# A change to a kernel

A Trainium2 kernel in raw Bass. Each change is traced through the code before it is run; then its result is given, and at the end why.

## The inputs

From the reference program:

~~~python
kernel_name = 'mk_xattn_ffn_d2_seqx_r4_804a04'
~~~

The reference program's inputs, by name, type and shape:

~~~text
x: float32 [4, 512, 256]
ctx_1024: float32 [4, 512, 256]
mask_Bx16xSxS2_ff0: float32 [4, 16, 512, 512]
L0_xattn_W_q: float32 [256, 512]
L0_xattn_W_k: float32 [256, 512]
L0_xattn_W_v: float32 [256, 256]
L0_xattn_W_o: float32 [256, 256]
L0_xattn_lambda_q1: float32 [16, 16]
L0_xattn_lambda_k1: float32 [16, 16]
L0_xattn_lambda_q2: float32 [16, 16]
L0_xattn_lambda_k2: float32 [16, 16]
L0_xattn_rms_scale: float32 [16]
L0_ffn_router_W: float32 [256, 8]
L0_ffn_router_b: float32 [8]
L0_ffn_W1: float32 [8, 256, 1024]
L0_ffn_b1: float32 [8, 1024]
L0_ffn_W2: float32 [8, 1024, 256]
L0_ffn_b2: float32 [8, 256]
L1_xattn_ln_l_w: float32 [256]
L1_xattn_ln_l_b: float32 [256]
L1_xattn_ln_c_w: float32 [256]
L1_xattn_ln_c_b: float32 [256]
L1_xattn_Wq: float32 [256, 1024]
L1_xattn_Wkv: float32 [256, 2048]
L1_xattn_Wo: float32 [1024, 256]
L1_xattn_bo: float32 [256]
L1_ffn_w1: float32 [1024, 256]
L1_ffn_conv_w: float32 [1024, 1, 3]
L1_ffn_conv_b: float32 [1024]
L1_ffn_w2: float32 [256, 1024]
~~~

## The kernel

This version passes the check below. Parts that the changes do not touch are left out, as marked.

~~~python
from contextlib import ExitStack
import numpy as np
import concourse.bass as bass
from concourse import mybir
F32 = mybir.dt.float32
BF16 = mybir.dt.bfloat16
I32 = mybir.dt.int32
ALU = mybir.AluOpType
ACT = mybir.ActivationFunctionType
AX = mybir.AxisListType
P = 128
BATCH, SEQ, DIM = 4, 512, 256
TOK_TILES = SEQ // P
ALL_TILES = BATCH * TOK_TILES
DK = DIM // P
# ... lines 16 to 42 left out
    def done(self, instruction):
        instruction.then_inc(self.sem, 1)
        self.n += 1
        return self.n
    def wait(self, n=None):
        n = self.n if n is None else n
        at = self.base + n
        self.eng.wait_ge(self.sem, at if self.turn is None else self.turn * self.per_turn + at)
def flat(ap):
    return ap.rearrange("p a n -> p (a n)")
def diff_attention(nc, ctx_outer, T, A):
    with ExitStack() as ctx:
        def sb(name, shape, dt=F32):
            return ctx.enter_context(nc.sbuf_tensor("a_" + name, shape, dt))
        def sem(name):
            return ctx_outer.enter_context(nc.semaphore("a_" + name))
        psum = [ctx.enter_context(nc.psum_tensor(f"a_bank{i}", [P, 512], F32)) for i in range(8)]
        score_ps, turn_ps, value_ps, job_ps = psum[0:4], psum[4:6], psum[6], psum[7]
        x_res, ident = T["x_res"], T["ident"]
        HALF = TOK_TILES // 2
        SCALE = 1.0 / float(np.sqrt(DH))
        PARTS = 3
        wq = sb("wq", [P, DK, FEATS])
        wk = sb("wk", [P, DK, FEATS])
        wv = sb("wv", [P, DK, DIM])
        wo = sb("wo", [P, DK, DIM])
# ... lines 69 to 84 left out
        oT = sb("oT", [P, DK, SEQ])
# ... lines 86 to 94 left out
        moments = sb("moments", [P, ALL_TILES, 2])
# ... lines 96 to 105 left out
        S = {n: sem(n) for n in names}
# ... lines 107 to 124 left out
        def planned(u, first, last, delay=0):
# ... lines 126 to 147 left out
        with nc.Block() as block:
# ... lines 149 to 322 left out
            def _(act):
# ... lines 324 to 338 left out
                def root(batches):
                    act.activation(rstd[:, 0, batches], moments[:, batches, 1], ACT.Sqrt, bias=T["eps"][:, :]).then_inc(S["act_setup"], 1)
# ... lines 341 to 383 left out
            def _(dve):
# ... lines 385 to 411 left out
                def split(i, c, bank=job_ps):
                    dve.wait_ge(S["part1"], c * 8 + i + 1)
                    if not (isinstance(c, int) and c == 0 and i < 1):
                        dve.wait_ge(S["part3"], c * 8 + i)
                    dve.scalar_tensor_tensor(out=rest[:, :], in0=bank[:, :], scalar=SCALE if i % 2 else 1.0,
                                             in1=part[:, i % 2, 0, :], op0=ALU.mult, op1=ALU.subtract).then_inc(S["rest_ready"], 1)
# ... lines 418 to 485 left out
                def add_out(i, c):
                    dve.wait_ge(S["wo_mm"], c * 2 + i + 1)
                    xq = flat(xv[:, one(c), i * 2 * DIM:(i + 1) * 2 * DIM])
# ... lines 489 to 551 left out
def layernorm_all(dve, own, sem_stats, sem_std, std_at, x_res, stats, moments, rstd, out, sem_batch=None):
# ... lines 553 to 567 left out
def experts(nc, ctx_outer, T, A):
    with ExitStack() as ctx:
        def sb(name, shape, dt=F32):
            return ctx.enter_context(nc.sbuf_tensor("b_" + name, shape, dt))
        def sem(name):
            return ctx_outer.enter_context(nc.semaphore("b_" + name))
        psum = [ctx.enter_context(nc.psum_tensor(f"b_bank{i}", [P, 512], F32)) for i in range(8)]
        x_res, ident = T["x_res"], T["ident"]
        stats = sb("stats", [P, ALL_TILES, 6])
        moments = sb("moments", [P, ALL_TILES, 2])
# ... lines 578 to 588 left out
        before = sb("before", [P, P], BF16)
# ... lines 590 to 620 left out
        S = {n: sem(n) for n in names}
        EB, NTILE = EXPERTS, ALL_TILES
        with nc.Block() as block:
# ... lines 624 to 669 left out
            def _(pe):
# ... lines 671 to 704 left out
                with pe.Fori(0, SLOT_TILES // 2) as i:
# ... lines 706 to 713 left out
                    def down(r):
                        pe.wait_ge(S["relu_act"], 2 * i + r + 1)
                        pe.wait_ge(S["relu_dve"], 2 * i + r + 1)
                        pe.wait_ge(S["all_w2_in"], 16 * EXPERTS)
                        for f in range(FF_TILES):
                            mm = pe.matmul(psum[6 + r][:, 0:DIM], hiddenT[:, r, f, :], flat(w2_all[:, bass.ds(experts_now[r] * FF_TILES + f, 1), :]),
                                           start=f == 0, stop=f == FF_TILES - 1)
                        mm.then_inc(S["y_mm"], 1)
# ... lines 722 to 762 left out
            def _(dve):
# ... lines 764 to 789 left out
                at, step = 0, 1
                while step < NTILE:
                    dve.tensor_copy(cum[:, 1 - at, 0:step, :], cum[:, at, 0:step, :])
                    do(dve.tensor_tensor(cum[:, 1 - at, step:, :], cum[:, at, step:, :], cum[:, at, 0:NTILE - step, :], ALU.add))
                    at, step = 1 - at, 2 * step
# ... lines 795 to 798 left out
                here, step = 1, 1
                while step < EB:
                    dve.tensor_copy(need[:, 3 - here, 0:step], need[:, here, 0:step])
                    do(dve.tensor_tensor(need[:, 3 - here, step:], need[:, here, step:], need[:, here, 0:EB - step], ALU.add))
                    here, step = 3 - here, 2 * step
# ... lines 804 to 855 left out
HD = 64
INNER = HEADS * HD
PAIRS = HEADS // 2
CLIP = 11.0
HID = 1024
HID_TILES = HID // P
ROUND = 1.5 * 2.0 ** 23
QMAX = 127.0
HALF_PAIRS = PAIRS // 2
def cross_attention_and_ffn(nc, ctx_outer, T, A, out):
    with ExitStack() as ctx:
        def sb(name, shape, dt=F32):
            return ctx.enter_context(nc.sbuf_tensor("c_" + name, shape, dt))
        def sem(name):
            return ctx_outer.enter_context(nc.semaphore("c_" + name))
        score_ps = ctx.enter_context(nc.psum_tensor("c_scores", [P, 4, 512], F32))
        value_ps = ctx.enter_context(nc.psum_tensor("c_values", [P, 2, 512], F32))
        sum_ps = ctx.enter_context(nc.psum_tensor("c_sums", [P, 512], F32))
        bank = ctx.enter_context(nc.psum_tensor("d_bank", [P, 512], F32))
        x_res, ident = T["x_res"], T["ident"]
        SCALE = HD ** -0.5
        QUARTER = SEQ // TOK_TILES
        wq = sb("wq", [P, DK, INNER])
        wkv = sb("wkv", [P, DK, 2 * INNER])
        wo = sb("wo", [P, PAIRS, DIM])
        bo = sb("bo", [P, DIM])
        ln_col = sb("ln_col", [P, 4, DK])
        stats = sb("stats", [P, ALL_TILES, 6])
        moments, rstd = T["moments"], T["rstd"]
        now = sb("now", [P, 2, 12])
        rows = sb("rows", [P, TOK_TILES, DIM])
        rowsT = sb("rowsT", [P, DK, SEQ])
        qT = sb("qT", [P, PAIRS, SEQ])
        oT = qT
# ... lines 890 to 893 left out
        key_sum = sb("key_sum", [P, 2, 2, SEQ])
# ... lines 895 to 898 left out
        w1T = sb("w1T", [P, DK, HID], BF16)
        w2T = sb("w2T", [P, HID_TILES, DIM], BF16)
        ones = sb("ones", [P, P])
        taps = sb("taps", [P, 4, HID_TILES])
# ... lines 903 to 907 left out
        d_rstd = sb("d_rstd", [P, 2, TOK_TILES])
        tok = sb("tok", [P, 4, TOK_TILES])
        tok2 = sb("tok2", [P, 4, TOK_TILES])
# ... lines 911 to 922 stand in the diff
            return act_h[:, f // 2, :].bitcast(BF16)[:, (f % 2) * SEQ:(f % 2 + 1) * SEQ]
# ... lines 924 to 934 stand in the diff
        ACT_JOBS, DVE_JOBS, N_JOBS = copied("a", len(JOBS)), copied("d", len(JOBS)), len(JOBS)
        EARLY = range(len(EARLY_JOBS))
        LATE = range(len(EARLY_JOBS), N_JOBS)
        STEPS = PAIRS * TOK_TILES
# ... lines 939 to 950 stand in the diff
            return bass.ds(b, 1)
        def over_batches(eng, body):
# ... lines 953 to 956 left out
        with nc.Block() as block:
# ... lines 958 to 996 left out
                sp.wait_ge(T["stored"], 16 * BATCH)
            @block.gpsimd
# ... lines 999 to 1006 stand in the diff
                s.then_inc(S["ones_ready"], 1)
                for t in range(ALL_TILES):
# ... lines 1009 to 1024 stand in the diff
                    pool.tensor_tensor(xb, xb, bo[:, :].rearrange("p (a n) -> p a n", a=1).broadcast_to([P, TOK_TILES, DIM]), ALU.add).then_inc(S["bo_added"], 1)
                    for p in range(PAIRS):
                        acc = key_sum[:, p % 2, :, :]
                        for k in range(1, TOK_TILES):
                            if k > 1:
                                own.wait()
                            elif not (first and p < 2):
                                pool.wait_ge(S["sums"], b * PAIRS + p - 1)
                            pool.wait_ge(S["exp"], b * STEPS + p * TOK_TILES + k + 1)
                            begin = prob[:, p % 2, 0, :, :] if k == 1 else acc
                            s = pool.tensor_tensor(acc, begin, prob[:, p % 2, k, :, :], ALU.add)
# ... lines 1036 to 1049 stand in the diff
                def job(b, first, j):
                    kind, f, _ = JOBS[j]
                    to = score_ps[:, j % 4, :]
                    upto = max(j - 3, {"ctx": 0, "k": 2, "v": 2, "lat": 0, "q": JOB_AT["lat", 1] + 1}[kind])
# ... lines 1054 to 1062 left out
                        pe.wait_ge(S["lat_ready"], b + 1)
                    if kind in ("lat", "ctx"):
                        for q in range(TOK_TILES):
# ... lines 1066 to 1072 stand in the diff
                    else:
                        t, half = f // 2, f % 2
                        for k in range(DK):
# ... lines 1076 to 1096 left out
                def key_sums(b, first, g):
                    pe.wait_ge(S["summed"], b * PAIRS + g + 1)
                    if g % HALF_PAIRS == 0 and not (first and g == 0):
                        pe.wait_ge(S["recip_ready"], b * 2 + g // HALF_PAIRS)
                    for m in range(2):
# ... lines 1102 to 1115 stand in the diff
                        pe.transpose(bank[:, j * HID_TILES:(j + 1) * HID_TILES], tap_rows[:, j, :], ident[0:HID_TILES, 0:HID_TILES])
                    pe.wait_ge(S["w_summed"], 4)
                    pe.matmul(bank[:, P:P + 4], ones[:, :], w_sum[:, :], start=True, stop=True).then_inc(S["bank_written"], 1)
                def turn_weight(n):
                    i, a, c = turned_weight(n)
                    pe.wait_ge(S["tern_ready"], 1 if i else 2)
                    pe.wait_ge(S["bank_read"], n + 1)
                    for r in range(4):
                        f = 4 * c + r
# ... lines 1125 to 1147 stand in the diff
                    for q in range(TOK_TILES):
                        mm = pe.transpose(bank[:, q * P:(q + 1) * P], top[:, 0, q * P:(q + 1) * P], ident[:, :])
                    mm.then_inc(S["bank_written"], 1)
                def down(b, half):
                    if half == 0:
                        pe.wait_ge(S["hq_ready"], b * HID_TILES)
                    pe.wait_ge(S["bank_read"], use(b, Y + half))
                    for t in range(2):
                        q = 2 * half + t
                        for f in range(HID_TILES):
                            mm = pe.matmul(bank[:, t * DIM:(t + 1) * DIM], hq(f)[:, q * P:(q + 1) * P], w2T[:, f, :],
                                           start=f == 0, stop=f == HID_TILES - 1)
                    mm.then_inc(S["bank_written"], 1)
# ... lines 1161 to 1165 left out
                def body(b, first, last):
# ... lines 1167 to 1173 left out
                    pe.wait_ge(S["pro_dve"], (b + 1) * DVE_JOBS)
                    for p in range(PAIRS + 1):
                        for k in range(0, TOK_TILES, 2):
# ... lines 1177 to 1183 stand in the diff
                                values(b, first, p - 1, k + 1)
                            if p == HALF_PAIRS + 2 and k == 0:
                                key_sums(b, first, HALF_PAIRS)
                        if p and p != HALF_PAIRS + 1:
                            key_sums(b, first, p - 1)
                    if not last:
                        for j in EARLY:
# ... lines 1191 to 1193 left out
                            if first and j in WEIGHT_AFTER:
                                turn_weight(WEIGHT_AFTER[j])
                            if not first and j == TOP_AFTER:
# ... lines 1197 to 1208 stand in the diff
                for k in range(DK):
                    turn_xq(BATCH, k)
# ... lines 1211 to 1216 stand in the diff
                down(BATCH, 1)
            @block.scalar
            def _(act):
                def root(i, src):
                    act.wait_ge(S["stats_ready"], i + 1)
                    act.activation(rstd[:, i, 0, :], src, ACT.Sqrt, bias=T["eps"][:, :]).then_inc(S["std_ready"], 1)
                act.wait_ge(S["ln_in"], 64 * DK)
                def copy_job(b, j):
                    kind, f, engines = JOBS[j]
                    from_bank = score_ps[:, j % 4, :]
# ... lines 1227 to 1232 stand in the diff
                        s = act.copy(v[:, f // 2, (f % 2) * 512:(f % 2 + 1) * 512], from_bank)
                    s.then_inc(S["pro_act"], 1)
                def evict(b, g):
                    act.wait_ge(S["values"], b * STEPS + (g + 1) * TOK_TILES)
                    act.copy(oT[:, g, :], value_ps[:, g % 2, :]).then_inc(S["evicted"], 1)
                def copy_weight(n):
# ... lines 1239 to 1244 left out
                    s.then_inc(S["bank_read"], 1)
                def token_root(b):
                    act.wait_ge(S["d_stats_ready"], b)
# ... lines 1248 to 1274 stand in the diff
                        act.activation(flat(side[:, :, :]), w_raw[:, i, c * 1024:(c + 1) * 1024], ACT.Abs, accum_out=w_sum[:, 2 * i + c:2 * i + c + 1]
                                       ).then_inc(S["w_summed"], 1)
                        act.wait_ge(S["w_summed"], 2 * i + c + 1)
                def body(b, first, last):
# ... lines 1279 to 1282 left out
                    for p in range(PAIRS):
                        for k in range(TOK_TILES):
                            n = p * TOK_TILES + k
                            act.wait_ge(S["clipped"], b * STEPS + n + 1)
                            tile = prob[:, p % 2, k, :, :]
# ... lines 1288 to 1295 stand in the diff
                    else:
                        for f in range(HID_TILES - 1):
                            silu(b, f)
# ... lines 1299 to 1302 left out
                    for j in [] if last else EARLY:
                        if j == 2 and not first:
                            silu(b, HID_TILES - 1)
# ... lines 1306 to 1325 stand in the diff
                def do(instruction):
                    own.done(instruction)
                    own.wait()
# ... lines 1329 to 1359 left out
                do(dve.tensor_tensor(moments[:, 1, :, 0], moments[:, 0, :, 1], rstd[:, 0, 1, :], ALU.mult))
                dve.tensor_tensor(moments[:, 1, :, 1], moments[:, 1, :, 0], rstd[:, 0, 1, :], ALU.mult).then_inc(S["stats_ready"], 1)
                dve.wait_ge(S["std_ready"], 2)
# ... lines 1363 to 1378 stand in the diff
                        if k == 0:
                            dve.wait_ge(S["summed"], b * PAIRS + p - 1)
                    dve.wait_ge(S["scores"], b * STEPS + p * TOK_TILES + k + 1)
                    dve.tensor_scalar(prob[:, p % 2, k, :, :], score_ps[:, 2 * (k % 2):2 * (k % 2) + 2, :], -CLIP, CLIP, ALU.max, ALU.min
                                      ).then_inc(S["clipped"], 1)
# ... lines 1384 to 1392 left out
                def normalise(b, g):
                    if g % HALF_PAIRS == 0:
                        dve.wait_ge(S["recip_in"], (b * 2 + g // HALF_PAIRS + 1) * 32)
                    dve.wait_ge(S["evicted"], b * PAIRS + g + 1)
                    dve.tensor_tensor(oT[:, g, :], oT[:, g, :], recip_b[:, g % HALF_PAIRS, :], ALU.mult).then_inc(S["normed"], 1)
                def add_out(b):
                    dve.wait_ge(S["bo_added"], b + 1)
                    for h in range(2):
                        dve.wait_ge(S["wo_mm"], 2 * b + h + 1)
                        xq = flat(xv[:, one(b), h * 512:(h + 1) * 512])
                        dve.tensor_tensor(xq, value_ps[:, h, :], xq, ALU.add).then_inc(S["wo_added"], 1)
                def weights_ternary():
# ... lines 1405 to 1408 left out
                    dve.tensor_scalar(taps[:, 0:3, :].rearrange("p j f -> p (j f)"), bank[:, 0:3 * HID_TILES], w_inv[:, 0:1], None, ALU.mult
                                      ).then_inc(S["bank_read"], 1)
                    do(dve.reciprocal(w_scale[:, :], w_inv[:, :]))
                    for i in (1, 0):
                        do(dve.tensor_scalar(w_raw[:, i, :], w_raw[:, i, :], w_scale[:, i:i + 1], ROUND, ALU.mult, ALU.add))
# ... lines 1414 to 1420 stand in the diff
                def tokens_moments(b):
                    for q in range(TOK_TILES):
                        s = dve.bn_aggr(d_moments[:, q, :], d_stats[:, q, :])
                    s.then_inc(S["d_stats_ready"], 1)
                def tokens_normalise(b):
                    dve.wait_ge(S["d_std_ready"], b)
                    do(dve.reciprocal(d_rstd[:, 1, :], d_rstd[:, 0, :]))
                    for q in range(TOK_TILES):
                        s = dve.tensor_scalar(z[:, q, :], flat(xv[:, one(b - 1), q * DIM:(q + 1) * DIM]),
                                              d_moments[:, q, 0:1], d_rstd[:, 1, q:q + 1], ALU.subtract, ALU.mult)
                    do(s)
                    do(dve.tensor_reduce(tok[:, 0, :], z[:, :, :], AX.X, ALU.max, apply_absolute_value=True))
                def tokens_scale(b):
                    do(dve.tensor_scalar(tok[:, 0, :], tok[:, 0, :], 1e-5, None, ALU.max))
                    own.done(dve.tensor_scalar(tok[:, 3, :], tok[:, 0, :], 1.0 / QMAX, None, ALU.mult))
                    do(dve.reciprocal(tok[:, 1, :], tok[:, 0, :]))
                    do(dve.tensor_scalar(tok[:, 2, :], tok[:, 1, :], QMAX, None, ALU.mult))
                def tokens_round(b):
                    for q in range(TOK_TILES):
                        s = dve.tensor_scalar(z[:, q, :], z[:, q, :], tok[:, 2, q:q + 1], ROUND, ALU.mult, ALU.add)
                    do(s)
                    dve.tensor_scalar(z[:, :, :], z[:, :, :], ROUND, None, ALU.subtract).then_inc(S["xq_ready"], 1)
                def spread_out(name, column):
# ... lines 1444 to 1458 stand in the diff
                                               apply_absolute_value=True))
                def top_both(b):
                    own.wait()
                    dve.tensor_tensor(top[:, 0, :], top[:, 0, :], top[:, 1, :], ALU.max).then_inc(S["top_done"], 1)
                def token_scales(b):
                    dve.wait_ge(S["bank_written"], use(b, TOP) + 1)
                    dve.tensor_reduce(tok2[:, 0, :], bank[:, :].rearrange("p (q n) -> p q n", n=P), AX.X, ALU.max).then_inc(S["bank_read"], 1)
                    dve.wait_ge(S["bank_read"], use(b, TOP) + 1)
                    do(dve.tensor_scalar(tok2[:, 0, :], tok2[:, 0, :], 1e-5, None, ALU.max))
                    own.done(dve.tensor_scalar(tok2[:, 3, :], tok2[:, 0, :], w_inv[:, 1:2], 1.0 / QMAX, ALU.mult, ALU.mult))
                    do(dve.reciprocal(tok2[:, 1, :], tok2[:, 0, :]))
# ... lines 1470 to 1569 stand in the diff
        T["x_res"] = ctx.enter_context(nc.sbuf_tensor("x_res", [P, ALL_TILES, DIM], F32))
        T["ident"] = ctx.enter_context(nc.sbuf_tensor("ident", [P, P], F32))
        T["eps"] = ctx.enter_context(nc.sbuf_tensor("eps", [P, 1], F32))
        T["slot"] = ctx.enter_context(nc.sbuf_tensor("slot", [P, ALL_TILES], I32))
        T["gate"] = ctx.enter_context(nc.sbuf_tensor("gate", [P, ALL_TILES], F32))
        T["moments"] = ctx.enter_context(nc.sbuf_tensor("moments", [P, 3, ALL_TILES, 2], F32))
        T["rstd"] = ctx.enter_context(nc.sbuf_tensor("rstd", [P, 3, 2, ALL_TILES], F32))
        T["zeros"] = ctx.enter_context(nc.sbuf_tensor("zeros", [P, DIM], F32))
        T["slots_zeroed"] = ctx.enter_context(nc.semaphore("slots_zeroed"))
        T["x_sorted"] = nc.dram_tensor("x_sorted", (FETCHED_TILES * P, DIM), F32, kind="Internal").ap()
        T["zero_count"] = 16 * FETCHED_TILES
        T["ident_ready"] = ctx.enter_context(nc.semaphore("ident_ready"))
        T["stored"] = ctx.enter_context(nc.semaphore("stored"))
# ... lines 1583 to 1609 left out
~~~

## The check

Each version is built for the chip and then run in the instruction-level simulator with its race detector on. The run must end, and the outputs must be finite and agree with the reference within bounds. A version can fail by a data race, a semaphore race, a deadlock, NaN or inf, wrong values, a read of memory that it has not written, or a refusal by the build. The simulator fills memory that was never written with NaN and refuses most reads of bytes that still belong to an earlier tile. The race detector takes semaphore waits and drains, with what follows from them, as order. Queue order serves between TensorE's matmuls and transposes, except in the row-tile case below; on another engine it does not order a compute instruction's write after an earlier compute instruction's read, whatever the distance. It also counts as data races, when nothing orders them, two engines on one PSUM bank and 32-partition quadrant, reads included; two matmuls from different row tiles of one tiling mode into one bank and quadrant; and two Pool instructions in which different Q7 cores both read or both write the same 16 partitions, the cores being counted from each operand's start partition. A wait on an engine's compute instruction covers its earlier compute instructions. Most reads of SBUF or PSUM bytes last written under another tensor's name are refused, padding included.

## Change 1, to the kernel above

~~~diff
--- before.py
+++ after.py
@@ -911,12 +911,12 @@
         spread = sb("spread", [P, TOK_TILES, P])
         undo = sb("undo", [P, SEQ])
         xqT = sb("xqT", [P, DK, SEQ], BF16)
-        h_pad = sb("h_pad", [P, 2, SEQ + 2])
+        latT = sb("latT", [P, DK, SEQ])
         side = sb("side", [P, 2, SEQ])
         act_h = sb("act_h", [P, HID_TILES, SEQ])
         top = sb("top", [P, 2, SEQ])
+        scaled = key_sum[:, 0, :, :]
         z = flat(side[:, :, :]).rearrange("p (q d) -> p q d", d=DIM)
-        up = top[:, 1, :]
         w_raw = flat(act_h[:, :, :]).rearrange("p (i n) -> p i n", i=2)
         tap_rows, tap_raw = spread[0:HID_TILES, :, :], undo[0:HID_TILES, 0:3 * P]
         def hq(f):
@@ -924,11 +924,11 @@
         names = ("w_in wkv_in ln_in bo_in stats_ready std_ready ones_ready ctx_in lat_ready ctx_ready bo_added "
                  "pro_mm pro_act pro_dve scores exp clipped summed values evicted sums recip_ready recip_out recip_in normed wo_mm wo_added dve_own pool_own "
                  "ffn_in taps_in w_summed rows_ready tern_ready bank_written bank_read "
-                 "d_stats_ready d_std_ready xq_ready undo_spread centre side_added conv_done silu top_done up_spread scaled_even hq_ready").split()
+                 "d_stats_ready d_std_ready xq_ready undo_spread wide_scaled centre silu top_done up_spread hq_ready tail_written tail_read").split()
         S = {n: sem(n) for n in names}
         gathered = [sem(f"gathered{g}") for g in range(BATCH)]
-        EARLY_JOBS = [("ctx", 0, "a"), ("ctx", 1, "a")] + [("k", f, "a") for f in range(PAIRS)] + [("v", f, "a") for f in range(8)]
-        JOBS = EARLY_JOBS + [("lat", 0, "d"), ("lat", 1, "d")] + [("q", f, "d") for f in range(PAIRS)]
+        EARLY_JOBS = [("ctx", 0, "a"), ("ctx", 1, "a")] + [("k", f, "a") for f in range(PAIRS)] + [("v", f, "a") for f in range(8)] + [("lat", 0, "a"), ("lat", 1, "a")]
+        JOBS = EARLY_JOBS + [("q", f, "d") for f in range(PAIRS)]
         JOB_AT = {(kind, f): j for j, (kind, f, _) in enumerate(JOBS)}
         def copied(engine, upto):
             return sum(engine in e for _, _, e in JOBS[:upto])
@@ -939,12 +939,17 @@
         WEIGHT_USES = 9
         XQ, UNDO, H, TOP, UP, Y, USES = 0, 2, 3, 11, 12, 13, 15
         def use(b, i):
-            return b * USES + (WEIGHT_USES - USES + i)
+            return b * USES + (WEIGHT_USES - USES + i) - (TOP if b is BATCH else 0)
+        def ring(n):
+            return score_ps[:, n % 4, :]
+        def wide_bank(b, f):
+            return ring(H + f) if b is BATCH else bank[:, :]
         def turned_weight(n):
             i, n = 1 - n // 4, n % 4
             return (i, n // 2, n % 2)
-        XQ_AFTER = {JOB_AT["q", 4]: 0, JOB_AT["q", 6]: 1}
+        XQ_AFTER = {JOB_AT["q", 5]: 0, JOB_AT["q", 6]: 1}
         TOP_AFTER, UP_AFTER = JOB_AT["k", 7], JOB_AT["v", 4]
+        DOWN_AFTER = (3, 6)
         TOTAL_AFTER = JOB_AT["ctx", 1]
         WEIGHT_AFTER = {JOB_AT["v", f]: f for f in range(8)}
         def one(b):
@@ -999,8 +1004,7 @@
             def _(pool):
                 own = Steps(pool, S["pool_own"])
                 pool.memset(pair_ones[:, :, :], 0.0)
-                pool.memset(ones[:, :], 1.0)
-                own.done(pool.memset(h_pad[:, :, :], 0.0))
+                own.done(pool.memset(ones[:, :], 1.0))
                 own.wait()
                 for j in range(HALF_PAIRS):
                     s = pool.memset(pair_ones[:, j, 16 * j:16 * (j + 1)], 1.0)
@@ -1009,16 +1013,6 @@
                     pool.indirect_dma_start(y_tok[:, t, :], None, T["y_sorted"], bass.IndirectOffsetOnAxis(T["slot"][:, t:t + 1], 0)
                                             ).then_inc(gathered[t // TOK_TILES], 16)
                 pool.wait_ge(S["bo_in"], 16)
-                def add_side(b, f):
-                    pool.wait_ge(S["centre"], b * HID_TILES + (f + 1 - HID_TILES))
-                    pool.tensor_tensor(act_h[:, f, :], act_h[:, f, :], side[:, f % 2, :], ALU.add).then_inc(S["side_added"], 1)
-                def scale_even(b):
-                    for n in range(HID_TILES // 2):
-                        if n == 0:
-                            pool.wait_ge(S["bank_read"], use(b, UP) + 1)
-                        else:
-                            pool.wait_ge(S["hq_ready"], b * HID_TILES + (2 * n - 1 - HID_TILES))
-                        pool.tensor_tensor(side[:, 0, :], up, act_h[:, 2 * n, :], ALU.mult).then_inc(S["scaled_even"], 1)
                 def body(b, first, last):
                     pool.wait_ge(S["lat_ready"], b + 1)
                     xb = x_res[:, bass.ds(b * TOK_TILES, TOK_TILES), :]
@@ -1036,14 +1030,7 @@
                             if k < TOK_TILES - 1:
                                 own.done(s)
                         s.then_inc(S["summed"], 1)
-                        if not first:
-                            add_side(b, p)
-                    if not first:
-                        scale_even(b)
                 over_batches(pool, own.over_turns(BATCH - 2, PAIRS * 2, body))
-                for f in range(HID_TILES):
-                    add_side(BATCH, f)
-                scale_even(BATCH)
             @block.tensor
             def _(pe):
                 pe.wait_ge(S["ones_ready"], 1)
@@ -1066,7 +1053,7 @@
                             mm = pe.transpose(to[:, q * P:(q + 1) * P], rows[:, q, f * P:(f + 1) * P], ident[:, :])
                     elif kind == "q":
                         for k in range(DK):
-                            mm = pe.matmul(to, wq[:, k, f * P:(f + 1) * P], rowsT[:, k, :], start=k == 0, stop=k == DK - 1)
+                            mm = pe.matmul(to, wq[:, k, f * P:(f + 1) * P], latT[:, k, :], start=k == 0, stop=k == DK - 1)
                     elif kind == "k":
                         for k in range(DK):
                             mm = pe.matmul(to, wkv[:, k, f * P:(f + 1) * P], rowsT[:, k, :], start=k == 0, stop=k == DK - 1)
@@ -1102,14 +1089,13 @@
                         mm = pe.matmul(sum_ps[m * HD:(m + 1) * HD, :], pair_ones[:, g % HALF_PAIRS, :], key_sum[:, g % 2, m, :],
                                        start=g % HALF_PAIRS == 0, stop=g % HALF_PAIRS == HALF_PAIRS - 1)
                     mm.then_inc(S["sums"], 1)
-                def project_out(b):
+                def project_out(b, half):
                     pe.wait_ge(S["normed"], (b + 1) * PAIRS)
-                    for q in range(TOK_TILES):
+                    for q in range(2 * half, 2 * half + 2):
                         for k in range(PAIRS):
-                            mm = pe.matmul(value_ps[:, q // 2, (q % 2) * DIM:(q % 2 + 1) * DIM], oT[:, k, q * P:(q + 1) * P], wo[:, k, :],
+                            mm = pe.matmul(value_ps[:, half, (q % 2) * DIM:(q % 2 + 1) * DIM], oT[:, k, q * P:(q + 1) * P], wo[:, k, :],
                                            start=k == 0, stop=k == PAIRS - 1)
-                        if q % 2:
-                            mm.then_inc(S["wo_mm"], 1)
+                    mm.then_inc(S["wo_mm"], 1)
                 def weights_total():
                     pe.wait_ge(S["rows_ready"], 1)
                     for j in range(4):
@@ -1125,23 +1111,40 @@
                         src = w_raw[:, 1, a * HID + f * P:a * HID + (f + 1) * P] if i else w_raw[:, 0, f * DIM + a * P:f * DIM + (a + 1) * P]
                         mm = pe.transpose(bank[:, r * P:(r + 1) * P], src, ident[:, :])
                     mm.then_inc(S["bank_written"], 1)
+                def free_ring(n):
+                    if n < 4:
+                        pe.wait_ge(S["clipped"], BATCH * STEPS)
+                    else:
+                        pe.wait_ge(S["tail_read"], n - 3)
                 def turn_xq(b, k):
                     pe.wait_ge(S["xq_ready"], b)
-                    pe.wait_ge(S["bank_read"], use(b, XQ + k))
+                    if b is BATCH:
+                        free_ring(XQ + k)
+                    else:
+                        pe.wait_ge(S["bank_read"], use(b, XQ + k))
+                    to = ring(XQ + k) if b is BATCH else bank[:, :]
                     for q in range(TOK_TILES):
-                        mm = pe.transpose(bank[:, q * P:(q + 1) * P], z[:, q, k * P:(k + 1) * P], ident[:, :])
-                    mm.then_inc(S["bank_written"], 1)
+                        mm = pe.transpose(to[:, q * P:(q + 1) * P], z[:, q, k * P:(k + 1) * P], ident[:, :])
+                    mm.then_inc(S["tail_written" if b is BATCH else "bank_written"], 1)
                 def turn_spread(b, name, i):
+                    tail = b is BATCH and i == UNDO
                     pe.wait_ge(S[name], b)
-                    pe.wait_ge(S["bank_read"], use(b, i))
+                    if tail:
+                        free_ring(i)
+                    else:
+                        pe.wait_ge(S["bank_read"], use(b, i))
+                    to = ring(i) if tail else bank[:, :]
                     for q in range(TOK_TILES):
-                        mm = pe.transpose(bank[:, q * P:(q + 1) * P], spread[:, q, :], ident[:, :])
-                    mm.then_inc(S["bank_written"], 1)
+                        mm = pe.transpose(to[:, q * P:(q + 1) * P], spread[:, q, :], ident[:, :])
+                    mm.then_inc(S["tail_written" if tail else "bank_written"], 1)
                 def wide(b, f):
-                    pe.wait_ge(S["bank_read"], use(b, H + f))
+                    if b is BATCH:
+                        free_ring(H + f)
+                    else:
+                        pe.wait_ge(S["bank_read"], use(b, H + f))
                     for k in range(DK):
-                        mm = pe.matmul(bank[:, :], w1T[:, k, f * P:(f + 1) * P], xqT[:, k, :], start=k == 0, stop=k == DK - 1)
-                    mm.then_inc(S["bank_written"], 1)
+                        mm = pe.matmul(wide_bank(b, f), w1T[:, k, f * P:(f + 1) * P], xqT[:, k, :], start=k == 0, stop=k == DK - 1)
+                    mm.then_inc(S["tail_written" if b is BATCH else "bank_written"], 1)
                 def turn_top(b):
                     pe.wait_ge(S["top_done"], b)
                     pe.wait_ge(S["bank_read"], use(b, TOP))
@@ -1177,7 +1180,7 @@
                             if p < PAIRS:
                                 scores(b, p * TOK_TILES + k)
                                 scores(b, p * TOK_TILES + k + 1)
-                            if p < PAIRS and k == 0 and not first:
+                            if p < PAIRS and k == 2 and not first:
                                 wide(b, p)
                             if p:
                                 values(b, first, p - 1, k)
@@ -1197,12 +1200,14 @@
                                 turn_top(b)
                             if not first and j == UP_AFTER:
                                 turn_spread(b, "up_spread", UP)
-                        project_out(b)
+                        project_out(b, 0)
+                        project_out(b, 1)
                     else:
+                        project_out(b, 0)
                         turn_top(b)
+                        project_out(b, 1)
                         turn_spread(b, "up_spread", UP)
-                        project_out(b)
-                    if not first:
+                    if not (first or last):
                         down(b, 0)
                         down(b, 1)
                 over_batches(pe, body)
@@ -1211,6 +1216,8 @@
                 turn_spread(BATCH, "undo_spread", UNDO)
                 for f in range(HID_TILES):
                     wide(BATCH, f)
+                    if f in DOWN_AFTER:
+                        down(BATCH - 1, DOWN_AFTER.index(f))
                 turn_top(BATCH)
                 turn_spread(BATCH, "up_spread", UP)
                 down(BATCH, 0)
@@ -1227,6 +1234,8 @@
                     act.wait_ge(S["pro_mm"], b * N_JOBS + j + 1)
                     if kind == "ctx":
                         s = act.activation(rowsT[:, f, :], from_bank, ACT.Identity, scale=ln_col[:, 2, f:f + 1], bias=ln_col[:, 3, f:f + 1])
+                    elif kind == "lat":
+                        s = act.activation(latT[:, f, :], from_bank, ACT.Identity, scale=ln_col[:, 0, f:f + 1], bias=ln_col[:, 1, f:f + 1])
                     elif kind == "k":
                         s = act.copy(kT[:, f, :], from_bank)
                     else:
@@ -1248,27 +1257,34 @@
                     act.activation(d_rstd[:, 0, :], d_moments[:, :, 1], ACT.Sqrt, bias=T["eps"][:, :]).then_inc(S["d_std_ready"], 1)
                 def copy_xq(b):
                     for k in range(DK):
-                        act.wait_ge(S["bank_written"], use(b, XQ + k) + 1)
-                        act.copy(xqT[:, k, :], bank[:, :]).then_inc(S["bank_read"], 1)
+                        if b is BATCH:
+                            act.wait_ge(S["tail_written"], XQ + k + 1)
+                            act.copy(xqT[:, k, :], ring(XQ + k)).then_inc(S["tail_read"], 1)
+                        else:
+                            act.wait_ge(S["bank_written"], use(b, XQ + k) + 1)
+                            act.copy(xqT[:, k, :], bank[:, :]).then_inc(S["bank_read"], 1)
                 def copy_undo(b):
-                    act.wait_ge(S["bank_written"], use(b, UNDO) + 1)
-                    act.copy(undo[:, :], bank[:, :]).then_inc(S["bank_read"], 1)
-                def copy_up(b):
-                    act.wait_ge(S["bank_written"], use(b, UP) + 1)
-                    act.copy(up, bank[:, :]).then_inc(S["bank_read"], 1)
-                def outer_taps(b, f):
-                    act.wait_ge(S["bank_read"], use(b, H + f) + 1)
-                    act.activation(act_h[:, f, :], h_pad[:, f % 2, 1:SEQ + 1], ACT.Identity, scale=taps[:, 1, f:f + 1], bias=taps[:, 3, f:f + 1])
-                    if f >= 2:
-                        act.wait_ge(S["side_added"], b * HID_TILES + (f - 1 - HID_TILES))
-                    act.activation(side[:, f % 2, :], h_pad[:, f % 2, 0:SEQ], ACT.Copy, scale=taps[:, 0, f:f + 1]).then_inc(S["centre"], 1)
+                    if b is BATCH:
+                        act.wait_ge(S["tail_written"], UNDO + 1)
+                        act.copy(undo[:, :], ring(UNDO)).then_inc(S["tail_read"], 1)
+                    else:
+                        act.wait_ge(S["bank_written"], use(b, UNDO) + 1)
+                        act.copy(undo[:, :], bank[:, :]).then_inc(S["bank_read"], 1)
+                def centre(b, f):
+                    act.wait_ge(S["wide_scaled"], b * HID_TILES + (f + 1 - HID_TILES))
+                    act.activation(act_h[:, f, :], wide_bank(b, f), ACT.Identity, scale=taps[:, 1, f:f + 1], bias=taps[:, 3, f:f + 1]
+                                   ).then_inc(S["centre"], 1)
                 def silu(b, f):
-                    act.wait_ge(S["conv_done"], b * HID_TILES + (f + 1 - HID_TILES))
+                    if b is BATCH:
+                        act.wait_ge(S["tail_read"], H + f + 1)
+                    else:
+                        act.wait_ge(S["bank_read"], use(b, H + f) + 1)
                     act.activation(act_h[:, f, :], act_h[:, f, :], ACT.Silu).then_inc(S["silu"], 1)
                 for j in EARLY:
+                    if j == JOB_AT["lat", 0]:
+                        root(0, moments[:, 0, :, 1])
+                        root(1, moments[:, 1, :, 1])
                     copy_job(0, j)
-                root(0, moments[:, 0, :, 1])
-                root(1, moments[:, 1, :, 1])
                 act.wait_ge(S["ffn_in"], 32)
                 for i in range(2):
                     for c in range(2):
@@ -1288,8 +1304,8 @@
                             act.activation(tile, tile, ACT.Exp).then_inc(S["exp"], 1)
                             if k == 0 and p >= 2:
                                 evict(b, p - 2)
-                            if k == 1 and not first:
-                                outer_taps(b, p)
+                            if k == 3 and not first:
+                                centre(b, p)
                     if first:
                         evict(b, PAIRS - 2)
                         evict(b, PAIRS - 1)
@@ -1306,20 +1322,17 @@
                         copy_job(b + 1, j)
                         if first and j in WEIGHT_AFTER:
                             copy_weight(WEIGHT_AFTER[j])
-                        if not first and j == UP_AFTER:
-                            copy_up(b)
                     if last:
                         silu(b, HID_TILES - 1)
-                        copy_up(b)
                 over_batches(act, body)
                 token_root(BATCH)
                 copy_xq(BATCH)
                 copy_undo(BATCH)
                 for f in range(HID_TILES):
-                    outer_taps(BATCH, f)
-                for f in range(HID_TILES):
-                    silu(BATCH, f)
-                copy_up(BATCH)
+                    centre(BATCH, f)
+                    if f:
+                        silu(BATCH, f - 1)
+                silu(BATCH, HID_TILES - 1)
             @block.vector
             def _(dve):
                 own = Steps(dve, S["dve_own"])
@@ -1363,16 +1376,11 @@
                 do(dve.reciprocal(rstd[:, 1, 1, :], rstd[:, 1, 0, :]))
                 do(dve.tensor_tensor(rstd[:, 1, 1, :], rstd[:, 1, 1, :], rstd[:, 0, 1, :], ALU.mult))
                 ready_lat(0)
-                dve.wait_ge(S["ln_in"], 64 * DK)
                 def copy_job(b, j):
                     kind, f, engines = JOBS[j]
                     from_bank = score_ps[:, j % 4, :]
                     dve.wait_ge(S["pro_mm"], b * N_JOBS + j + 1)
-                    if kind == "lat":
-                        s = dve.tensor_scalar(rowsT[:, f, :], from_bank, ln_col[:, 0, f:f + 1], ln_col[:, 1, f:f + 1], ALU.mult, ALU.add)
-                    else:
-                        s = dve.tensor_scalar(qT[:, f, :], from_bank, SCALE, None, ALU.mult)
-                    s.then_inc(S["pro_dve"], 1)
+                    dve.tensor_scalar(qT[:, f, :], from_bank, SCALE, None, ALU.mult).then_inc(S["pro_dve"], 1)
                 def clip(b, p, k):
                     if p >= 2:
                         dve.wait_ge(S["values"], b * STEPS + (p - 2) * TOK_TILES + k + 1)
@@ -1414,7 +1422,6 @@
                         do(dve.tensor_scalar(w_raw[:, i, :], w_raw[:, i, :], ROUND + 1.0, ROUND - 1.0, ALU.min, ALU.max))
                         dve.tensor_scalar(w_raw[:, i, :], w_raw[:, i, :], ROUND, None, ALU.subtract).then_inc(S["tern_ready"], 1)
                 def tokens_stats(b):
-                    dve.wait_ge(S["wo_added"], b * 2)
                     for q in range(TOK_TILES):
                         s = dve.bn_stats(d_stats[:, q, :], flat(xv[:, one(b - 1), q * DIM:(q + 1) * DIM]))
                     own.done(s)
@@ -1444,15 +1451,21 @@
                     dve.tensor_tensor(spread[:, :, :], ones[:, :].rearrange("p (a n) -> p a n", a=1).broadcast_to([P, TOK_TILES, P]),
                                       column.rearrange("p (t a) -> p t a", a=1).broadcast_to([P, TOK_TILES, P]), ALU.mult).then_inc(S[name], 1)
                 def scale_wide(b, f):
-                    dve.wait_ge(S["bank_written"], use(b, H + f) + 1)
-                    if f >= 2:
-                        dve.wait_ge(S["centre"], b * HID_TILES + (f - 1 - HID_TILES))
-                        dve.wait_ge(S["conv_done"], b * HID_TILES + (f - 1 - HID_TILES))
-                    dve.tensor_tensor(h_pad[:, f % 2, 1:SEQ + 1], bank[:, :], undo[:, :], ALU.mult).then_inc(S["bank_read"], 1)
+                    if b is BATCH:
+                        dve.wait_ge(S["tail_written"], H + f + 1)
+                    else:
+                        dve.wait_ge(S["bank_written"], use(b, H + f) + 1)
+                    to = wide_bank(b, f)
+                    dve.tensor_tensor(to, to, undo[:, :], ALU.mult).then_inc(S["wide_scaled"], 1)
+                def first_tap(b, f):
+                    dve.wait_ge(S["centre"], b * HID_TILES + (f + 1 - HID_TILES))
+                    own.done(dve.scalar_tensor_tensor(out=act_h[:, f, 1:SEQ], in0=wide_bank(b, f)[:, 0:SEQ - 1], scalar=taps[:, 0, f:f + 1],
+                                                      in1=act_h[:, f, 1:SEQ], op0=ALU.mult, op1=ALU.add))
                 def last_tap(b, f):
-                    dve.wait_ge(S["side_added"], b * HID_TILES + (f + 1 - HID_TILES))
-                    dve.scalar_tensor_tensor(out=act_h[:, f, :], in0=h_pad[:, f % 2, 2:SEQ + 2], scalar=taps[:, 2, f:f + 1], in1=act_h[:, f, :],
-                                             op0=ALU.mult, op1=ALU.add).then_inc(S["conv_done"], 1)
+                    own.wait()
+                    dve.scalar_tensor_tensor(out=act_h[:, f, 0:SEQ - 1], in0=wide_bank(b, f)[:, 1:SEQ], scalar=taps[:, 2, f:f + 1],
+                                             in1=act_h[:, f, 0:SEQ - 1], op0=ALU.mult, op1=ALU.add
+                                             ).then_inc(S["tail_read" if b is BATCH else "bank_read"], 1)
                 def top_half(b, c):
                     dve.wait_ge(S["silu"], b * HID_TILES + (4 * (c + 1) - HID_TILES))
                     own.done(dve.tensor_reduce(top[:, c, :], act_h[:, 4 * c:4 * (c + 1), :].rearrange("p f n -> p n f"), AX.X, ALU.max,
@@ -1470,100 +1483,124 @@
                     do(dve.tensor_scalar(tok2[:, 2, :], tok2[:, 1, :], QMAX, None, ALU.mult))
                     spread_out("up_spread", tok2[:, 2, :])
                 def quantise(b):
+                    dve.wait_ge(S["bank_written"], use(b, UP) + 1)
                     for n in range(HID_TILES // 2):
-                        g = 2 * n
-                        if n == 0:
+                        for r in range(2):
+                            s = dve.tensor_tensor(scaled[:, r, :], bank[:, :], act_h[:, 2 * n + r, :], ALU.mult)
+                            if n == HID_TILES // 2 - 1 and r:
+                                s.then_inc(S["bank_read"], 1)
+                            else:
+                                own.done(s)
+                        own.wait()
+                        if n == HID_TILES // 2 - 1:
                             dve.wait_ge(S["bank_read"], use(b, UP) + 1)
-                        own.done(dve.tensor_tensor(side[:, 1, :], up, act_h[:, g + 1, :], ALU.mult))
-                        dve.wait_ge(S["scaled_even"], b * (HID_TILES // 2) + (n + 1 - HID_TILES // 2))
-                        own.wait()
-                        dve.tensor_scalar(hq(g), side[:, 0, :], ROUND, ROUND, ALU.add, ALU.subtract).then_inc(S["hq_ready"], 1)
-                        dve.tensor_scalar(hq(g + 1), side[:, 1, :], ROUND, ROUND, ALU.add, ALU.subtract).then_inc(S["hq_ready"], 1)
-                        dve.wait_ge(S["hq_ready"], b * HID_TILES + (g + 2 - HID_TILES))
-                def add_ffn(b):
-                    for q in range(TOK_TILES):
-                        if q % 2 == 0:
-                            dve.wait_ge(S["bank_written"], use(b, Y + q // 2) + 1)
+                        for r in range(2):
+                            dve.tensor_scalar(hq(2 * n + r), scaled[:, r, :], ROUND, ROUND, ALU.add, ALU.subtract).then_inc(S["hq_ready"], 1)
+                        dve.wait_ge(S["hq_ready"], b * HID_TILES + (2 * n + 2 - HID_TILES))
+                def add_ffn(b, half):
+                    dve.wait_ge(S["bank_written"], use(b, Y + half) + 1)
+                    for t in range(2):
+                        q = 2 * half + t
                         xq = flat(xv[:, one(b - 1), q * DIM:(q + 1) * DIM])
-                        s = dve.scalar_tensor_tensor(out=xq, in0=bank[:, (q % 2) * DIM:(q % 2 + 1) * DIM], scalar=tok2[:, 3, q:q + 1], in1=xq,
+                        s = dve.scalar_tensor_tensor(out=xq, in0=bank[:, t * DIM:(t + 1) * DIM], scalar=tok2[:, 3, q:q + 1], in1=xq,
                                                      op0=ALU.mult, op1=ALU.add)
-                        if q % 2:
-                            s.then_inc(S["bank_read"], 1)
+                    s.then_inc(S["bank_read"], 1)
                 def prepare(b, step):
                     if step == 0:
-                        tokens_stats(b)
+                        tokens_normalise(b)
                     elif step == 1:
-                        tokens_moments(b)
-                        tokens_normalise(b)
+                        tokens_scale(b)
                     elif step == 2:
-                        tokens_scale(b)
+                        spread_out("undo_spread", tok[:, 3, :])
                     elif step == 3:
-                        spread_out("undo_spread", tok[:, 3, :])
-                    elif step == 4:
                         tokens_round(b)
-                PREPARE_BEFORE = {JOB_AT["lat", 0]: 0, JOB_AT["q", 0]: 1, JOB_AT["q", 1]: 2, JOB_AT["q", 2]: 3, JOB_AT["q", 3]: 4}
+                PREPARE_BEFORE = {JOB_AT["q", 0]: 0, JOB_AT["q", 1]: 1, JOB_AT["q", 2]: 2, JOB_AT["q", 3]: 3}
                 def body(b, first, last):
                     for j in LATE:
                         if not first and j in PREPARE_BEFORE:
                             prepare(b, PREPARE_BEFORE[j])
-                        if not first and j == JOB_AT["lat", 1]:
-                            own.wait()
                         copy_job(b, j)
                     for p in range(PAIRS):
                         for k in range(TOK_TILES):
                             clip(b, p, k)
-                            if k == 0 and not first:
-                                scale_wide(b, p)
-                            if k == 2 and p and not first:
-                                last_tap(b, p - 1)
+                            if not first:
+                                if k == 0 and p:
+                                    first_tap(b, p - 1)
+                                elif k == 1 and p:
+                                    last_tap(b, p - 1)
+                                elif k == 2:
+                                    scale_wide(b, p)
                             if p == HALF_PAIRS + 1:
                                 invert(b, first, 0, k)
-                            if p == PAIRS - 1:
-                                normalise(b, k)
                         if p == 2 and not last:
                             ready_ctx(b + 1)
                     if not first:
+                        first_tap(b, HID_TILES - 1)
                         last_tap(b, HID_TILES - 1)
-                        top_half(b, 0)
+                    for g in range(HALF_PAIRS):
+                        normalise(b, g)
                     for k in range(TOK_TILES):
                         invert(b, first, 1, k)
                     if first:
                         weights_ternary()
                     else:
+                        top_half(b, 0)
+                        if not last:
+                            top_half(b, 1)
+                            top_both(b)
+                    for g in range(HALF_PAIRS, PAIRS):
+                        normalise(b, g)
+                    if last:
                         top_half(b, 1)
                         top_both(b)
-                    for g in range(HALF_PAIRS, PAIRS):
-                        normalise(b, g)
-                    if not first:
-                        token_scales(b)
                     if not last:
                         ready_lat(b + 1)
                     if not first:
+                        token_scales(b)
+                    if not (first or last):
                         quantise(b)
                     add_out(b)
-                    if not first:
-                        add_ffn(b)
+                    if first or last:
+                        dve.wait_ge(S["wo_added"], (b + 1) * 2)
+                        tokens_stats(b + 1)
+                        own.wait()
+                    else:
+                        dve.wait_ge(S["wo_added"], (b + 1) * 2)
+                        add_ffn(b, 0)
+                        tokens_stats(b + 1)
+                        own.wait()
+                        add_ffn(b, 1)
+                    tokens_moments(b + 1)
+                    if last:
+                        for step in range(4):
+                            if step == 2:
+                                dve.wait_ge(S["bank_written"], use(b, UP) + 1)
+                            prepare(BATCH, step)
+                        quantise(b)
                 dve.wait_ge(S["taps_in"], 32)
                 for j in range(3):
                     s = dve.tensor_copy(tap_rows[:, j, :], tap_raw.rearrange("f (p j) -> f j p", j=3)[:, j, :])
                 s.then_inc(S["rows_ready"], 1)
                 over_batches(dve, own.over_turns(BATCH - 2, DVE_CD, body))
-                for step in range(5):
-                    prepare(BATCH, step)
-                    if step == 0:
-                        own.wait()
                 for f in range(HID_TILES):
                     scale_wide(BATCH, f)
                     if f:
+                        first_tap(BATCH, f - 1)
                         last_tap(BATCH, f - 1)
+                    if f == 3:
+                        add_ffn(BATCH - 1, 0)
+                    if f == 6:
+                        top_half(BATCH, 0)
+                first_tap(BATCH, HID_TILES - 1)
                 last_tap(BATCH, HID_TILES - 1)
-                top_half(BATCH, 0)
+                add_ffn(BATCH - 1, 1)
                 top_half(BATCH, 1)
                 top_both(BATCH)
                 token_scales(BATCH)
                 quantise(BATCH)
-                add_ffn(BATCH)
-DVE_CD = 2 + 2 + 1 + 3 + 4 + 1 + 2 + 4 + 4
+                add_ffn(BATCH, 0)
+                add_ffn(BATCH, 1)
+DVE_CD = 4 + 1 + 3 + 1 + 4 + 8 + 2 + 7 + 4
 def program(nc, A, out):
     with ExitStack() as ctx:
         T = {}
~~~

### Trace

1. Diff hunks, in order.
 - Buffers: `h_pad` (2·514·4 = 4112 B) goes, `latT` (2·512·4 = 4096 B) comes; `scaled` aliases `key_sum[:, 0]`; `up` goes.
 - Names: `wide_scaled`, `tail_written` and `tail_read` come; `side_added`, `conv_done` and `scaled_even` go. Lat jobs move to ACT.
 - `use` gets a `TOP` offset for BATCH; `ring` and `wide_bank` put the tail on `score_ps`.
 - Pool: the `h_pad` memset, `add_side` and `scale_even` go.
 - PE: `q` reads `latT`; `project_out` is split; `free_ring` is added; `wide` moves to k == 2; the last body's `down` moves into the tail after f = 3 and f = 6.
 - ACT: lat copies, `centre`, `silu` with new waits; `copy_up` goes.
 - DVE: in-place `scale_wide`, `first_tap` and `last_tap`, two-row `quantise`, split `add_ffn`, reordered body, new tail and `DVE_CD`.

2. Space and operands. The tensors' own sizes shrink by 16 B in all. `dve.tensor_tensor(to, to, undo[:, :], ALU.mult)` has one PSUM and one SBUF input and writes fp32, which the Trainium skill's PSUM page allows (at most one PSUM tensor input). `scalar_tensor_tensor` in the taps likewise has one PSUM input. The edge columns 0 and SEQ-1 get no outer tap, which equals the old zero padding. Legal.

3. Does the `use` numbering stay dense? For b = 3, `use(3, i)` = 45 - 6 + i = 39 + i, so UP is 51 and Y is 52 and 53. For BATCH it is 60 - 6 - 11 + i = 43 + i, so TOP is 54, UP 55, Y 56 and 57. The tail's XQ, UNDO and H uses go to the ring with n = 0..10. No number is skipped or repeated, and `down(3, 1)` (53) is issued before `turn_top(BATCH)` (54).

4. Body convolution, middle batch, p = 3. PE issues scores for k = 2 and 3, then `wide(b, 3)`, which waits `bank_read` for use H+3; `last_tap(b, 2)` supplies that increment at p = 3, k = 1 on DVE. DVE then reaches k == 2 and `scale_wide(b, 3)`, whose `wide_scaled` lets ACT run `centre(b, 3)` at k == 3. At p = 4, k = 0, `first_tap(b, 3)` waits `centre`. Thus ACT and DVE take the bank in turn, and the DVE write of `scale_wide` reaches `first_tap` through ACT's semaphore. `last_tap` starts with `own.wait()`, so it sees the first tap's `act_h`. No cycle appears at p = 0 either, since DVE needs only `clip` there.

5. Own-step count. Printed steps in a middle turn: normalise 3, scale 4, round 1, first taps 8, top halves 2, token scales 4, quantise 7, stats 1, in all 30. The old printed steps made 19 against a constant of 2+2+1+3+4+1+2+4+4 = 23, so 4 sit in unprinted helpers. 30 + 4 = 34, and the new `DVE_CD` is 4+1+3+1+4+8+2+7+4 = 34. It agrees.

6. `latT` for the first time. `copy_job(0, j)` on ACT for lat writes both halves before `pro_act`; the q matmuls of that batch follow the lat jobs. The wait that carries `pro_act` into q is in left-out lines. For a later batch, ACT overwrites `latT` after the q matmuls whose completion DVE saw through `pro_mm` and passed on through the clips and `exp`. `root(0)` and `root(1)` now precede the lat jobs, as DVE's `ready_lat(0)` needs them.

7. `scaled` over `key_sum[:, 0]`. Pool's last write to slot 0 (p = 6) precedes the PE sums, whose result the second inversion consumes before `quantise`; the inversion's own wait is unprinted. Pool's next-batch write waits `exp` of the next batch, which follows DVE's clip and so `quantise`. Within `quantise`, `own.wait()` and the `bank_read` wait stand before the rounding, and `hq_ready` stands before `scaled` is reused.

8. Ring entry in the tail. n = 0..3 wait `clipped` at BATCH·STEPS, so all scores have been read. n = 4 waits `tail_read` 1, n = 6 waits 3, n = 7 waits 4, n = 9 waits 6. The reads are numbered: xq 1 and 2, undo 3, `last_tap(BATCH, f)` 4 + f. Each slot's previous reader is thereby done, and `silu(BATCH, f)` waits H + f + 1 = f + 4, matching its tap.

9. Does the deferred `down(BATCH - 1, half)` still find its operand? It reads `hq(f)`, and
 `return act_h[:, f // 2, :].bitcast(BF16)[:, (f % 2) * SEQ:(f % 2 + 1) * SEQ]`
 places the eight bf16 tiles in `act_h[:, 0..3]`. `quantise(3)` fills them at the end of the last body. In the tail, ACT runs `centre(BATCH, f)`, which writes the whole of `act_h[:, f, :]`. Its only wait is `wide_scaled` at 4·8 + f + 1 - 8 = 25 + f, raised by `scale_wide(BATCH, f)`, which waits `tail_written` H + f + 1.

10. First trip: `wide(BATCH, 0)` posts `tail_written` 4, DVE scales ring slot 3, and ACT writes `act_h[:, 0, :]`, replacing `hq(0)` and `hq(1)`. PE meanwhile issues wide 1, 2, 3 (waiting `tail_read` 1, 2, 3, all from copies before any centre) and then `down(3, 0)`, which waits only `hq_ready` 24 and `bank_read` 52. Nothing orders this read against the ACT writes of `act_h[:, 0..3]`, in either direction. The architecture page states that engines run in parallel and synchronise only through semaphores, so the accesses are unordered.

11. Could another `hq` copy or a PE-to-ACT wait save it? `wide(BATCH, f)` signals before `down`, so its semaphore cannot cover the later matmul. `add_ffn(3, 0)` waits for the down result, but it comes on DVE after `scale_wide(BATCH, 3)`; centres 0 to 3 have been released by then. Only from f = 4 does a centre follow `down(3, 0)`, and that no longer touches `act_h[:, 0..3]`. The race stands.

12. The second half: `wide(BATCH, 6)` waits `tail_read` 6, posted by `last_tap(BATCH, 2)`, so `act_h[:, 0..2]` is overwritten before `down(3, 1)` on every schedule. Its output for batch 2's tokens would be computed from fp32 convolution bytes read as bf16: wrong or non-finite. In the old version both `down` calls stood in the last body, before `wide(BATCH, 0)`, which put these reads before the overwrite.

13. Remaining places. Tail progress: `down(3, 0)` needs 52, supplied by `quantise(3)`; `add_ffn(3, 0)` gives 53; `add_ffn(3, 1)` gives 54 for `turn_top`. `top_half(BATCH, 0)` after f = 6 needs four silus, and ACT gives the fourth after `centre(BATCH, 4)`. No deadlock. `spread` is rewritten for BATCH only after `bank_written` shows the UP transposes done.

14. Weighing. The first fault met is the unordered pair `centre(BATCH, 0..3)` (ACT write) and `down(BATCH - 1, 0)` (PE read) on `act_h`; the corrupted second half comes later and would surface only in the values. The forecast is a report by the race detector on `act_h`.

Verdict before the run: it fails with a data race (chance of passing: 3 in 100).

### Result

The version failed with a data race.

~~~text
RaceCondition: Single-core race (core 0)
WRITE(c_xqT) without proper synchronization with prior op READ(c_xqT) which is PE instruction #4149, but this WRITE is only synchronized with PE instructions through #4140.
Prior Instruction I-11033 :  PE Matmult wait:S[c_clipped]>=128 out=[dt.float32@c_scores_set+1536:[[2048, 128], [1, 512]]] in=[dt.bfloat16@c_xqT_set:[[1024, 128], [1, 512]], dt.bfloat16@c_w1T_set:[[2048, 128], [1, 128]]] start_tensor_calc=True stop_tensor_calc=False tile_size=(128, 128) tile_position=(0, 0) 
Current Instruction I-11768 : ACT TensorCopy wait:S[c_tail_written]>=1 out=[dt.bfloat16@c_xqT_set:[[1024, 128], [1, 512]]] in=[dt.float32@c_scores_set:[[2048, 128], [1, 512]]]  update:S[c_tail_read]++1
~~~

## Trying a fix

ACT's `copy_xq(BATCH)` writes `c_xqT` after `tail_written` 1, which covers PE through #4140. Nine instructions later (four transposes, four more, one matmul) #4149 is the first matmul of `wide(BATCH, 0)`, in slot 3 (+1536). Its `free_ring(H + f)` waits only `c_clipped` 128, so it reads xqT before the copy. Formerly `bank_read` covered that copy and `undo`; moving the tail to `free_ring` lost both. PE needs `tail_read` 3 once before the wide loop. That also orders `undo` for `scale_wide` and the first three increments before `last_tap`'s. Steps 9 to 12 hold a separate fault: `centre` overwrites the operand of the deferred `down`. Holding the `hq` of `quantise(3)` in `oT`, free after `add_out`, keeps the deferral; with `down(3, 1)` behind `wide(BATCH, 6)`, a wait for it before `centre(BATCH, 0)` would block.

~~~diff
--- before.py
+++ after.py
@@ -920,6 +920,6 @@
         w_raw = flat(act_h[:, :, :]).rearrange("p (i n) -> p i n", i=2)
         tap_rows, tap_raw = spread[0:HID_TILES, :, :], undo[0:HID_TILES, 0:3 * P]
-        def hq(f):
-            return act_h[:, f // 2, :].bitcast(BF16)[:, (f % 2) * SEQ:(f % 2 + 1) * SEQ]
+        def hq(f, held=act_h):
+            return held[:, f // 2, :].bitcast(BF16)[:, (f % 2) * SEQ:(f % 2 + 1) * SEQ]
         names = ("w_in wkv_in ln_in bo_in stats_ready std_ready ones_ready ctx_in lat_ready ctx_ready bo_added "
                  "pro_mm pro_act pro_dve scores exp clipped summed values evicted sums recip_ready recip_out recip_in normed wo_mm wo_added dve_own pool_own "
@@ -1152,5 +1152,5 @@
                         mm = pe.transpose(bank[:, q * P:(q + 1) * P], top[:, 0, q * P:(q + 1) * P], ident[:, :])
                     mm.then_inc(S["bank_written"], 1)
-                def down(b, half):
+                def down(b, half, held=act_h):
                     if half == 0:
                         pe.wait_ge(S["hq_ready"], b * HID_TILES)
@@ -1159,5 +1159,5 @@
                         q = 2 * half + t
                         for f in range(HID_TILES):
-                            mm = pe.matmul(bank[:, t * DIM:(t + 1) * DIM], hq(f)[:, q * P:(q + 1) * P], w2T[:, f, :],
+                            mm = pe.matmul(bank[:, t * DIM:(t + 1) * DIM], hq(f, held)[:, q * P:(q + 1) * P], w2T[:, f, :],
                                            start=f == 0, stop=f == HID_TILES - 1)
                     mm.then_inc(S["bank_written"], 1)
@@ -1215,8 +1215,9 @@
                     turn_xq(BATCH, k)
                 turn_spread(BATCH, "undo_spread", UNDO)
+                pe.wait_ge(S["tail_read"], H)
                 for f in range(HID_TILES):
                     wide(BATCH, f)
                     if f in DOWN_AFTER:
-                        down(BATCH - 1, DOWN_AFTER.index(f))
+                        down(BATCH - 1, DOWN_AFTER.index(f), oT)
                 turn_top(BATCH)
                 turn_spread(BATCH, "up_spread", UP)
@@ -1483,5 +1484,5 @@
                     do(dve.tensor_scalar(tok2[:, 2, :], tok2[:, 1, :], QMAX, None, ALU.mult))
                     spread_out("up_spread", tok2[:, 2, :])
-                def quantise(b):
+                def quantise(b, held=act_h):
                     dve.wait_ge(S["bank_written"], use(b, UP) + 1)
                     for n in range(HID_TILES // 2):
@@ -1496,5 +1497,5 @@
                             dve.wait_ge(S["bank_read"], use(b, UP) + 1)
                         for r in range(2):
-                            dve.tensor_scalar(hq(2 * n + r), scaled[:, r, :], ROUND, ROUND, ALU.add, ALU.subtract).then_inc(S["hq_ready"], 1)
+                            dve.tensor_scalar(hq(2 * n + r, held), scaled[:, r, :], ROUND, ROUND, ALU.add, ALU.subtract).then_inc(S["hq_ready"], 1)
                         dve.wait_ge(S["hq_ready"], b * HID_TILES + (2 * n + 2 - HID_TILES))
                 def add_ffn(b, half):
@@ -1577,5 +1578,5 @@
                                 dve.wait_ge(S["bank_written"], use(b, UP) + 1)
                             prepare(BATCH, step)
-                        quantise(b)
+                        quantise(b, oT)
                 dve.wait_ge(S["taps_in"], 32)
                 for j in range(3):
~~~

The new wait needs only the three ACT copies, whose `tail_written` increments PE has already queued, so no cycle arises. DVE writes `oT` after `add_out` has seen `wo_mm` 8, past the last projection read, and `down(3, ...)` reads it after `hq_ready` 24. Own-step counts and space stay the same. The risks are an alias of `qT` or a wait in left-out lines, and a later fault in the reordered bodies that the first race hid. A pass is more likely than not. Chance of passing: 77 in 100.

The patched version passed the check.

The pass confirms that order on `xqT` was missing. No run isolates the `oT` hunks, so moving the `hq` of `quantise(3)` rests on steps 9 to 12, not on a failure seen. The patch cures both and keeps the deferred `down`. It gives up the overlap of `wide(BATCH, 0)` with `copy_undo`, since the matmul needs only the two xq copies. The patched version was not run on a chip.

## Why change 1 failed

Rule, from the architecture page: engines are ordered only through semaphores. `free_ring(n)` proves that a PSUM slot is free. For `wide(BATCH, 0)` (n = 3) its wait on `clipped` covers no write of `xqT`; for `wide(BATCH, 1)` its wait on `tail_read` 1 covers only the first xq copy; from f = 2 on it happens to cover both. Before the change, `wide` waited `bank_read` to `use(b, H + f)`, which counted both xq copies and the undo copy. A chip would be harmed: the matmul can multiply the previous batch's `xqT` (not run).

The trace in hindsight. Right outcome, wrong cause: the trace named `act_h`; the message names `xqT`. Step 8 decided it: its `free_ring` counts are right, but it asked only whether each slot's "previous reader is thereby done", not whether `wide`'s operand was written.

Step 14 is false: "The first fault met is the unordered pair `centre(BATCH, 0..3)`" and "a report by the race detector on `act_h`". The first one met is on `c_xqT`. Its claim that the second half "would surface only in the values" is false too: `down(3, 1)` also reads `act_h[:, 3]`, and none of its waits covers `centre(BATCH, 3)`, so that pair is unordered as well.

The `act_h` fault of steps 9 to 12 holds in the code, but no run reported it. The patched version lacks it: `quantise(b, oT)` puts the `hq` of `quantise(3)` outside `act_h`.

Step 5's 4 unprinted steps, step 6's wait that carries `pro_act` into q and step 7's inversion wait rested on left-out lines. Step 4's reason for p = 0, that "DVE needs only `clip` there", is false: at k == 2 DVE also runs `scale_wide(b, 0)`, which waits for `wide(b, 0)`. This did not decide the result.

To carry over. When a change moves a matmul from a shared bank to a ring of banks, list every order the old bank wait carried: check that some wait, the new one or another, still covers the writers of the SBUF operands, here `xqT` and `undo`, besides the slot's readers.
